# A change to a kernel

A Trainium2 kernel in raw Bass. Each change is traced through the code before it is run; then its result is given, and at the end why.

## The inputs

From the reference program:

~~~python
kernel_name = 'mk_decoder_postln_d2_seqx_r4_3867a3'
~~~

The reference program's inputs, by name, type and shape:

~~~text
x: float32 [4, 512, 512]
ctx_512: float32 [4, 512, 128]
L0_attn_Wq: float32 [512, 512]
L0_attn_bq: float32 [512]
L0_attn_Wk: float32 [512, 512]
L0_attn_bk: float32 [512]
L0_attn_Wv: float32 [512, 512]
L0_attn_bv: float32 [512]
L0_attn_Wo: float32 [512, 512]
L0_attn_bo: float32 [512]
L0_ffn_w_gate: float32 [2048, 512]
L0_ffn_w_up: float32 [2048, 512]
L0_ffn_w_down: float32 [512, 2048]
L1_attn_Wq: float32 [512, 512]
L1_attn_bq: float32 [512]
L1_attn_Wk: float32 [512, 512]
L1_attn_bk: float32 [512]
L1_attn_Wv: float32 [512, 512]
L1_attn_bv: float32 [512]
L1_attn_Wo: float32 [512, 512]
L1_attn_bo: float32 [512]
L1_xattn_Wq: float32 [128, 128]
L1_xattn_Wk: float32 [128, 128]
L1_xattn_gamma_raw: float32 []
L1_ffn_router_w: float32 [16, 512]
L1_ffn_router_bias: float32 [16]
L1_ffn_Wu: float32 [16, 512, 256]
L1_ffn_Wg: float32 [16, 512, 256]
L1_ffn_Wd: float32 [16, 256, 512]
L1_ffn_Su: float32 [1, 512, 512]
L1_ffn_Sg: float32 [1, 512, 512]
L1_ffn_Sd: float32 [1, 512, 512]
~~~

## The kernel

This version passes the check below. Parts that the changes do not touch are left out, as marked.

~~~python
import concourse.bass as bass
from concourse import mybir
from contextlib import ExitStack
F32 = mybir.dt.float32
F32R = mybir.dt.float32r
BF16 = mybir.dt.bfloat16
U32 = mybir.dt.uint32
I32 = mybir.dt.int32
ALU = mybir.AluOpType
ACT = mybir.ActivationFunctionType
AX = mybir.AxisListType
P = 128
NB = 4
S = 512
D = 512
NT = S // P
KC = D // P
BANK = 512
# ... lines 19 to 21 left out
class Steps:
    def __init__(self, eng, sem, turn, per):
        self.eng, self.sem, self.turn, self.per, self.n = eng, sem, turn, per, 0
    def __call__(self, inst):
        self.n += 1
        inst.then_inc(self.sem, 1)
        self.eng.wait_ge(self.sem, self.turn * self.per + self.n)
    def done(self):
        assert self.n == self.per, (self.n, self.per)
# ... lines 31 to 33 left out
    def _():
        nc.clear_and_free_semaphores(taken)
        nc.all_engine_barrier()
    def sem(name):
        taken.append(nc.alloc_semaphore(name=f"{tag}_{name}"))
        return taken[-1]
    return sem
RSTD_STEPS = 25
def rstd_steps(nc, stats, mean, var, y, a):
    v = nc.vector
    even, odd = stats[:, :, 0:3], stats[:, :, 3:6]
    yield v.tensor_tensor(mean, even[:, :, 1], odd[:, :, 1], ALU.add)
    yield v.tensor_tensor(a, even[:, :, 1], odd[:, :, 1], ALU.subtract)
    yield v.tensor_tensor(var, even[:, :, 2], odd[:, :, 2], ALU.add)
    yield v.tensor_scalar(mean, mean, 0.5, None, ALU.mult)
    yield v.tensor_tensor(a, a, a, ALU.mult)
    yield v.tensor_scalar(var, var, 1.0 / D, LN_EPS, ALU.mult, ALU.add)
    yield v.scalar_tensor_tensor(out=var, in0=a, scalar=0.25, in1=var, op0=ALU.mult, op1=ALU.add)
    yield v.tensor_scalar(a.bitcast(I32), var.bitcast(I32), 1, None, ALU.logical_shift_right)
    yield v.tensor_scalar(y.bitcast(I32), a.bitcast(I32), -1.0, 1597463007.0, ALU.mult, ALU.add)
    for _ in range(4):
        yield v.tensor_tensor(a, y, y, ALU.mult)
        yield v.tensor_tensor(a, a, var, ALU.mult)
        yield v.tensor_scalar(a, a, -0.5, 1.5, ALU.mult, ALU.add)
        yield v.tensor_tensor(y, y, a, ALU.mult)
# ... lines 59 to 64 stand in the diff
    yield from rstd_steps(nc, t["stats"][:], t["mean"][:], t["var"][:], t["rstd"][:], t["tmp"][:])
def emit_layernorm(nc, step, z, out, t):
    for inst in moment_steps(nc, t, z):
        step(inst)
    for i in range(NT):
        step(nc.vector.tensor_scalar(out[:, i, :], z[:, i, :], t["mean"][:, i:i + 1], t["rstd"][:, i:i + 1],
                                     ALU.subtract, ALU.mult))
LN_STEPS = RSTD_STEPS + 2 * NT
def ln_scratch(sb, tag):
    return dict(stats=sb(f"{tag}_stats", [P, NT, 6], F32), mean=sb(f"{tag}_mean", [P, NT], F32),
                var=sb(f"{tag}_var", [P, NT], F32), rstd=sb(f"{tag}_rstd", [P, NT], F32),
                tmp=sb(f"{tag}_tmp", [P, NT], F32))
def stage_self_attention(nc, tag, X, C, wts, bias_qk, bias_rows, x_src=None):
# ... lines 78 to 80 left out
    GROUPS = NB * G
    SCALE = HD ** -0.5
    MOMENTS = NT + RSTD_STEPS
    pe, ve, ac, gp = nc.tensor, nc.vector, nc.scalar, nc.gpsimd
    ctx = ExitStack()
    with ctx:
        sb = lambda n, s, d: ctx.enter_context(nc.sbuf_tensor(f"{tag}_{n}", s, d))
        ps = lambda n, s: ctx.enter_context(nc.psum_tensor(f"{tag}_{n}", s, F32))
        sem = own_semaphores(nc, ctx, f"{tag}")
# ... lines 90 to 108 left out
        M = [ps(f"M{i}", [P, 2 * BANK]) for i in range(2)]
        T = ps("T", [P, 2 * BANK])
# ... lines 111 to 122 left out
        shifted = sem("shifted")
        residual, moments, applied, tail = sem("residual"), sem("moments"), sem("applied"), sem("tail")
# ... lines 125 to 180 left out
        block = ctx.enter_context(nc.Block())
        @block.sync
        def _(sp):
            if x_src is not None:
                sp.dma_start(X[:, 0, :, :], x_src[:, 0, :, :]).then_inc(x_in, 16)
            sp.dma_start(WS[0], wts[0]).then_inc(w_in[0], 16)
            sp.dma_start(WS[1], wts[1]).then_inc(w_in[1], 16)
            sp.dma_start(BQK[:], bias_qk).then_inc(b_in, 16)
            sp.dma_start(BR[:], bias_rows).then_inc(b_in, 16)
            for w in range(2, 4):
                sp.wait_ge(w_lo, w - 1)
                sp.dma_start(WS[w % 2], wts[w]).then_inc(w_in[w % 2], 16)
            sp.wait_ge(ones_set, 2)
            for n in range(GROUPS):
                stack(sp, n, (0, 2))
                if x_src is not None and 1 <= n < NB:
                    sp.dma_start(X[:, n, :, :], x_src[:, n, :, :]).then_inc(x_in, 16)
        @block.gpsimd
        def _(pool):
# ... lines 200 to 204 left out
            def apply_norm(b):
                pool.wait_ge(residual, NT * (b + 1))
                pool.wait_ge(moments, MOMENTS * (b + 1))
                for i in range(NT):
                    gp.tensor_scalar(X[:, b, i, :], X[:, b, i, :], ln["mean"][:, i:i + 1], ln["rstd"][:, i:i + 1],
                                     ALU.subtract, ALU.mult).then_inc(applied, 1)
# ... lines 211 to 224 left out
        def _(act):
            act.sem_inc(t_free, 2)
            for x in plan:
# ... lines 228 to 231 left out
                elif x[0] == "M" and x[1] == "xt":
                    half = x[2][1]
                    act.wait_ge(m_full, at["xt", x[2]] + 1)
                    ac.activation(XTH[:, 2 * half:2 * half + 2, :].rearrange("p k s -> p (k s)"),
                                  M[at["xt", x[2]] % 2][:], ACT.Identity).then_inc(hi_done, 1)
                elif x[0] == "M" and x[1] == "qk":
# ... lines 238 to 246 left out
                    ac.activation(HL[:, 1, :], src[:, 0:BANK], ACT.Identity, bias=BQK[:, 0, c:c + 1]).then_inc(qk_hi, 1)
                    act.wait_ge(m_full, at["qk", n] + 1)
                    ac.activation(HL[:, 2, :], src[:, BANK:], ACT.Identity, bias=BQK[:, 1, c:c + 1]).then_inc(qk_hi, 1)
                elif x[0] == "M" and x[1] == "mt":
                    n = x[2]
                    act.wait_ge(m_free, drained("mt", n))
                    act.dma_start(QKS[R:R + 1, n % 2, 0, :, :].bitcast(F32).rearrange("p h (i q) -> p (h i) q", i=NT),
                                  mT[:, :].bitcast(F32)).then_inc(shifted, 16)
                elif x[0] == "S":
# ... lines 256 to 260 left out
                    for k in range(2):
                        bank = slice(BANK * k, BANK * (k + 1))
                        act.wait_ge(t_full, 2 * (5 * n + s) + k + 1)
                        ac.activation(PT[:, s, bank], T[:, bank], ACT.Exp, scale=SCALE).then_inc(t_free, 1)
                elif x[0] == "R":
# ... lines 266 to 270 left out
                    ac.activation(ATH[:, g, :], AQ[:], ACT.Identity).then_inc(at_hi, 1)
        @block.vector
        def _(dve):
            dve.sem_inc(m_free, 2)
            pending = iter(())
            def layernorm_moments(b):
                done = MOMENTS * b
                dve.wait_ge(m_free, drained("out", (b, 1)))
                if b >= 1:
                    dve.wait_ge(applied, NT * b)
# ... lines 281 to 362 left out
            step = Steps(dve, tail, 0, NT)
            for i in range(NT):
                step(ve.tensor_scalar(X[:, b, i, :], X[:, b, i, :], ln["mean"][:, i:i + 1], ln["rstd"][:, i:i + 1],
                                      ALU.subtract, ALU.mult))
            step.done()
        @block.tensor
        def _(t):
# ... lines 370 to 378 left out
            for x in plan:
# ... lines 380 to 458 left out
                elif x[0] == "P":
                    n, part = x[1:]
# ... lines 461 to 482 left out
def stage_cross_attention(nc, X, C, A, FW):
# ... lines 484 to 487 left out
    GROUPS = NB * KV
    STEPS_S = 16
    MOMENTS = NT + RSTD_STEPS
# ... lines 491 to 494 left out
    pe, ve, ac, gp = nc.tensor, nc.vector, nc.scalar, nc.gpsimd
    ctx = ExitStack()
    with ctx:
        sb = lambda n, s, d: ctx.enter_context(nc.sbuf_tensor(f"x0_{n}", s, d))
        ps = lambda n, s: ctx.enter_context(nc.psum_tensor(f"x0_{n}", s, F32))
        sem = own_semaphores(nc, ctx, f"x0")
# ... lines 501 to 519 left out
        cut = sb("cut", [P, 2, 3], F32)
        M = [ps(f"M{i}", [P, 2 * BANK]) for i in range(2)]
        T = [ps(f"T{i}", [P, BANK]) for i in range(3)]
# ... lines 523 to 531 left out
        x_out = sem("x_out")
# ... lines 533 to 536 left out
        shifted = sem("shifted")
        norm = sem("norm")
        added, moments, applied = sem("added"), sem("moments"), sem("applied")
# ... lines 540 to 573 left out
        block = ctx.enter_context(nc.Block())
# ... lines 575 to 667 left out
                gp.tensor_scalar(FW["mean"][:], wall[:, 0, :], 1.0 / (D * FF), FEPS, ALU.mult, ALU.max).then_inc(cut_made, 1)
                pool.wait_ge(cut_made, 1)
                for i, factor in enumerate((0.5, -0.5)):
                    gp.tensor_scalar(cut[:, i, :], FW["mean"][:], factor, None, ALU.mult).then_inc(cut_made, 1)
# ... lines 672 to 694 left out
                    gp.tensor_scalar(X[:, b, i, :], Z[b % 2][:, i, :], ln["mean"][:, i:i + 1], ln["rstd"][:, i:i + 1],
                                     ALU.subtract, ALU.mult).then_inc(applied, 1)
# ... lines 697 to 743 left out
        def _(dve):
# ... lines 745 to 748 left out
            step = Steps(dve, norm, 0, GROUPS + 1 + NT)
            delay, pending = 0, iter(())
            def layernorm_moments(b):
                done = MOMENTS * b
# ... lines 753 to 807 left out
                step(ve.tensor_scalar(X[:, b, i, :], z[:, i, :], ln["mean"][:, i:i + 1], ln["rstd"][:, i:i + 1],
                                      ALU.subtract, ALU.mult))
# ... lines 810 to 866 left out
def stage_ffn(nc, X, C, A, FW):
    F = 2048
    FC = F // P
    NTILE = NB * NT
    QB, EPS = 128.0, 1e-5
    CW = F ** -0.5
    pe, ve, ac, gp = nc.tensor, nc.vector, nc.scalar, nc.gpsimd
    ctx = ExitStack()
    with ctx:
        sb = lambda n, s, d: ctx.enter_context(nc.sbuf_tensor(f"ffn_{n}", s, d))
        ps = lambda n, w: ctx.enter_context(nc.psum_tensor(f"ffn_{n}", [P, w], F32))
        sem = own_semaphores(nc, ctx, f"ffn")
        XF = X[:].rearrange("p b i d -> p (b i) d")
# ... lines 880 to 889 left out
        small = lambda n, w: sb(n, [P, w], F32)
# ... lines 891 to 895 left out
        stats = sb("stats", [P, NTILE, 6], F32)
        mean, var, rstd, tmp = (small(n, NTILE) for n in ("mean", "var", "rstd", "tmp"))
# ... lines 898 to 914 left out
        z_done, stat, norm = sem("z_done"), sem("stat"), sem("norm")
# ... lines 916 to 925 left out
        block = ctx.enter_context(nc.Block())
        @block.sync
        def _(sp):
            sp.dma_start(WG[:].rearrange("p k n -> p (k n)"), FW["scratch"][0].rearrange("p q n -> p (q n)")).then_inc(gate_in, 16)
            sp.dma_start(WU[:].rearrange("p k n -> p (k n)"), FW["scratch"][1].rearrange("p q n -> p (q n)")).then_inc(up_in, 16)
            sp.dma_start(SIGN[:], A["signs"].rearrange("p (c n) -> p c n", c=4)[:, 0:2, 0:2 * P]).then_inc(sign_in, 16)
            sp.dma_start(WD[:].rearrange("p c n -> p (c n)"), FW["scratch"][2].rearrange("p q n -> p (q n)")).then_inc(down_in, 16)
        @block.gpsimd
        def _(pool):
            pool.memset(magic[:], MAGIC).then_inc(ones_set, 1)
            pool.wait_ge(prep, PREP)
            for t in range(NTILE):
                pool.wait_ge(xq_done, t)
                gp.tensor_scalar(XQF[:], XF[:, t, :], xscale[:, t:t + 1], MAGIC, ALU.mult, ALU.add).then_inc(xq1, 1)
                pool.wait_ge(xq1, t + 1)
                if t:
                    pool.wait_ge(xt_full, t)
                gp.tensor_scalar(XQ[:], XQF[:], MAGIC, QB - 1, ALU.subtract, ALU.min).then_inc(xq_done, 1)
        @block.scalar
        def _(act):
# ... lines 946 to 960 left out
            def scale(t, v):
                act.wait_ge(quant, QSTEPS * (t + 1))
                ac.activation(Y[:, HALVES[v]], Y[:, HALVES[v]], ACT.Identity, scale=yscale[:, 0:1],
                              bias=magic[:, 0:1]).then_inc(rounded, 1)
            def step(s):
# ... lines 966 to 994 left out
        def _(dve):
# ... lines 996 to 1005 left out
            def lower(t, v):
                dve.wait_ge(th_hi, 2 * t + v + 1)
                cs = slice(8 * v, 8 * v + 8)
                ve.tensor_tensor(ITL[:, cs, :].rearrange("p c n -> p (c n)"), TT[:],
                                 ITH[:, cs, :].bitcast(F32).rearrange("p c n -> p (c n)"), ALU.subtract).then_inc(th_free, 1)
# ... lines 1011 to 1023 left out
            def clip(t, v):
# ... lines 1025 to 1027 left out
                ve.tensor_scalar(YQ[:, HALVES[v]], Y[:, HALVES[v]], MAGIC, QB - 1, ALU.subtract, ALU.min).then_inc(yq_done, 1)
            def step(s):
# ... lines 1030 to 1059 left out
                if projected(s):
                    t = s - 3
                    dve.wait_ge(d_full, t + 1)
                    ve.scalar_tensor_tensor(out=XF[:, t, :], in0=GU[:, 0:BANK], scalar=deq[:, t:t + 1],
                                            in1=XF[:, t, :], op0=ALU.mult, op1=ALU.add).then_inc(d_free, 1)
# ... lines 1065 to 1078 left out
                if projected(s):
                    t = s - 3
                    dve.wait_ge(d_free, t + 1)
                    ve.bn_stats(stats[:, t, :], XF[:, t, :]).then_inc(stat, 1)
            for s in STEPS_F:
                step(s)
            dve.wait_ge(stat, NTILE)
            fin = Steps(dve, norm, 0, RSTD_STEPS + NTILE)
# ... lines 1087 to 1092 left out
        def _(t_):
# ... lines 1094 to 1162 left out
            def step(s):
# ... lines 1164 to 1189 left out
def stage_graph(nc, X, C, A):
    E, TOPK, HALVINGS = 128, 153, 25
    NTILE = NB * NT
    DVE_TILES = 8
    SCALE = 1.0 / (32 ** 0.5 * 4)
    pe, ve, ac, gp = nc.tensor, nc.vector, nc.scalar, nc.gpsimd
    ctx = ExitStack()
    with ctx:
        sb = lambda n, s, d: ctx.enter_context(nc.sbuf_tensor(f"graph_{n}", s, d))
        ps = lambda n, w: ctx.enter_context(nc.psum_tensor(f"graph_{n}", [P, w], F32))
        sem = own_semaphores(nc, ctx, f"graph")
        XF = X[:].rearrange("p b i d -> p (b i) d")
        small = lambda n, w: sb(n, [P, w], F32)
# ... lines 1203 to 1205 left out
        SIM = sb("SIM", [P, NTILE, S], F32)
        SIGM = sb("SIGM", [P, NT, S], F32)
        L = sb("L", [P, NT, S], F32)
        SUM = sb("SUM", [P, NT, S], F32)
        XS = sb("XS", [P, NT, S], F32)
        seen_v = sb("seen_v", [P, DVE_TILES, S], BF16)
        seen_a = sb("seen_a", [P, NTILE - DVE_TILES, S], BF16)
# ... lines 1213 to 1222 stand in the diff
        def _(sp):
            sp.dma_start(CT[:], A["ctxT"].rearrange("b e s -> e b s")).then_inc(q["loaded"], 16)
            sp.dma_start(WQK[:], A["graph_w"]).then_inc(q["loaded"], 16)
            sp.dma_start(graw[:], A["gamma"]).then_inc(q["loaded"], 16)
        @block.tensor
        def _(t):
            t.wait_ge(q["loaded"], 48)
            with t.Fori(0, NB) as b:
# ... lines 1231 to 1243 left out
            with t.Fori(0, NB) as b:
                t.wait_ge(q["masked"], b * NT + NT)
                for v in range(2):
                    t.wait_ge(q["summed"], b * 2 + v)
                    for j in range(2):
                        i = 2 * v + j
                        for m in range(NT):
                            last = pe.transpose(PP[2 * v][:, BANK * j + P * m:BANK * j + P * (m + 1)],
                                                L[:, m, P * i:P * (i + 1)], C["ident"][:])
                    last.then_inc(q["turned"], 1)
        @block.scalar
        def _(act):
            act.wait_ge(q["loaded"], 48)
            ac.activation(gamma[:], graw[:], ACT.Sigmoid).then_inc(q["gam"], 1)
            with act.Fori(0, NB) as b:
# ... lines 1259 to 1261 left out
                for v in range(2):
                    act.wait_ge(q["sim_full"], b * 2 + v + 1)
                    act.sem_inc(q["between"], 1)
                    ac.activation(SIM[:, bass.ds(b * NT + 2 * v, 2), :].rearrange("p i s -> p (i s)"), PP[1 + v][:],
                                  ACT.Copy, scale=SCALE).then_inc(q["sim_taken"], 1)
            with act.Fori(0, HALVINGS) as n:
                act.wait_ge(q["mid_done"], n + 1)
                for t in range(DVE_TILES, NTILE):
                    inst = ac.activation(seen_a[:, t - DVE_TILES, :], SIM[:, t, :], ACT.Sign, scale=-1.0,
# ... lines 1271 to 1285 stand in the diff
            pre = Steps(dve, q["gam2"], 0, 2)
            pre(ve.tensor_scalar(g2[:], gamma[:], -1.0, 2.0, ALU.mult, ALU.add))
            pre(ve.tensor_scalar(gh[:], gamma[:], 0.5, None, ALU.mult))
            with dve.Fori(0, NB) as b:
                r = Steps(dve, q["ranged"], b, 4)
                for v in range(2):
                    dve.wait_ge(q["sim_taken"], b * 2 + v + 1)
                    sim = SIM[:, bass.ds(b * NT + 2 * v, 2), :]
                    r(ve.tensor_reduce(low[:, bass.ds(b * NT + 2 * v, 2)], sim, AX.X, ALU.min))
                    r(ve.tensor_reduce(width[:, bass.ds(b * NT + 2 * v, 2)], sim, AX.X, ALU.max))
            first = Steps(dve, q["spread"], 0, 2)
            first(ve.tensor_tensor(width[:], width[:], low[:], ALU.subtract))
            first(ve.tensor_scalar(width[:], width[:], 0.5, None, ALU.mult))
            with dve.Fori(0, HALVINGS) as n:
                k = Steps(dve, q["halved"], n, 4)
                ve.tensor_tensor(mid[:], low[:], width[:], ALU.add).then_inc(q["mid_done"], 1)
                dve.wait_ge(q["mid_done"], n + 1)
                for t in range(DVE_TILES):
                    inst = ve.tensor_scalar(seen_v[:, t, :], SIM[:, t, :], mid[:, t:t + 1], 0.0, ALU.is_ge, ALU.add,
# ... lines 1305 to 1309 left out
                dve.wait_ge(q["counted_a"], n + 1)
                k(ve.scalar_tensor_tensor(out=take[:, DVE_TILES:], in0=count[:, DVE_TILES:],
                                          scalar=S + 1.5 - 2 * TOPK, in1=width[:, DVE_TILES:],
                                          op0=ALU.is_le, op1=ALU.mult))
# ... lines 1314 to 1329 stand in the diff
                    dve.wait_ge(q["summed"], b * 2 + v + 1)
                    for j in range(2):
                        i = 2 * v + j
                        dve.wait_ge(q["xs"], b * NT + i + 1)
                        ve.scalar_tensor_tensor(out=XF[:, b * NT + i, :], in0=SUM[:, i, :], scalar=gh[:, 0:1],
# ... lines 1335 to 1348 stand in the diff
    with ctx:
        T = {}
        def keep(n, shape, dtype):
            T[n] = ctx.enter_context(nc.sbuf_tensor(f"moe_{n}", shape, dtype))
        keep("share", [P, 2, NTILE], F32)
        keep("slot", [P, 2, NTILE], U32)
        keep("slot_token", [P, SLOT_TILES], U32)
        keep("weight_row", [P, SLOT_TILES], U32)
        dram = lambda n, shape, dt: nc.dram_tensor(f"moe_{n}", shape, dt, kind="Internal").ap()
        T["x_rows"] = dram("x_rows", (NTILE * P, D), F32)
        T["y_rows"] = dram("y_rows", (SLOT_TILES * P, D), F32)
# ... lines 1360 to 1366 stand in the diff
    ctx = ExitStack()
    with ctx:
        sb = lambda n, s, d: ctx.enter_context(nc.sbuf_tensor(f"share_{n}", s, d))
        ps = lambda n, w: ctx.enter_context(nc.psum_tensor(f"share_{n}", [P, w], F32))
        sem = own_semaphores(nc, ctx, f"share")
        XF = X[:].rearrange("p b i d -> p (b i) d")
# ... lines 1373 to 1417 left out
        block = ctx.enter_context(nc.Block())
        @block.sync
        def _(sp):
            sp.dma_start(RW[:], A["router_wT"].rearrange("(k p) e -> p k e", p=P)).then_inc(q["router_in"], 16)
            sp.dma_start(RB[:], A["router_b"]).then_inc(q["router_in"], 16)
            for j in range(2):
                sp.dma_start(RAW[:, j, :], A["experts"][NE + j]).then_inc(q["w_in"], 16)
            sp.dma_start(T["x_rows"].rearrange("(t p) d -> p t d", p=P), XF).then_inc(q["copied"], 16)
            sp.wait_ge(q["made"], 8)
            sp.dma_start(T["table"].rearrange("(p t) o -> p (t o)", p=P), zero[:]).then_inc(q["zeroed"], 16)
            sp.wait_ge(q["copied"], 16)
            sp.wait_ge(q["scattered"], 16 * 2 * NTILE)
            sp.dma_start(T["slot_token"][:], T["table"].rearrange("(p t) o -> p (t o)", p=P)).then_inc(q["table_in"], 16)
            sp.wait_ge(q["table_in"], 16)
        @block.gpsimd
        def _(pool):
            IMP = dict(allow_small_or_imprecise_dtypes=True)
            pool.iota(IOTA[:], pattern=[[0, NTILE], [1, NE]], base=0, channel_multiplier=0, **IMP).then_inc(q["made"], 1)
            pool.iota(token_id[:], pattern=[[P, NTILE]], base=0, channel_multiplier=1).then_inc(q["made"], 1)
            pool.iota(tile_no[:], pattern=[[1, SLOT_TILES]], base=0, channel_multiplier=0, **IMP).then_inc(q["made"], 1)
            pool.iota(row[:], pattern=[[0, 1]], base=0, channel_multiplier=1, **IMP).then_inc(q["made"], 1)
            pool.memset(ones[:], 1.0).then_inc(q["made"], 1)
            pool.memset(first[:], 0.0).then_inc(q["made"], 1)
            pool.memset(zero[:], 0).then_inc(q["made"], 1)
            pool.wait_ge(q["made"], 7)
            pool.affine_select(out=earlier[:], in_=ones[:], compare_op=ALU.is_gt, fill=0.0,
                               base=0, pattern=[[1, P]], channel_multiplier=-1).then_inc(q["made"], 1)
            pool.wait_ge(q["made"], 8)
            pool.wait_ge(q["zeroed"], 16)
            pool.wait_ge(q["routed"], ROUTE)
            for t in range(NTILE):
                for k in range(2):
                    pool.indirect_dma_start(out=T["table"], out_offset=bass.IndirectOffsetOnAxis(place[:, k, t:t + 1], 0),
                                            in_=token_id[:, t:t + 1], in_offset=None).then_inc(q["scattered"], 16)
            pool.wait_ge(q["scattered"], 16 * 2 * NTILE)
        @block.scalar
        def _(act):
            act.sem_inc(q["y_full"], DONE0)
            act.wait_ge(q["router_in"], 32)
            ac.activation(RWH[:], RW[:], ACT.Copy).then_inc(q["router_hi"], 1)
            for n in range(2 * NB):
                b, kk = n // 2, n % 2
                act.wait_ge(q["xt_full"], n + 1)
                ac.activation(XTH[:, 2 * kk:2 * kk + 2, S * b:S * (b + 1)], UG[n % 2][:].rearrange("p (k s) -> p k s", k=2),
                              ACT.Copy).then_inc(q["xt_hi"], 1)
            act.wait_ge(q["routed"], 4)
            ac.activation(EX[:], EX[:], ACT.Exp).then_inc(q["ex_done"], 1)
            act.wait_ge(q["w_in"], 32)
            with act.Fori(0, 2) as j:
                act.wait_ge(q["y_full"], j * (4 * NB) + DONE0)
                act.sem_inc(q["between"], 1)
                ac.activation(WH[:], RAW[:, bass.ds(j, 1), :].rearrange("p o w -> p (o w)"), ACT.Copy).then_inc(q["w_hi"], 1)
                for m in range(NB):
                    for h in range(2):
                        act.wait_ge(q["ug_full"], j * (2 * NB) + 2 * m + h + 1)
                        ac.activation(SU[:, h, :], UG[h][:, 0:BANK], ACT.Silu).then_inc(q["silu_done"], 1)
                    for h in range(2):
                        act.wait_ge(q["ug_free"], j * (2 * NB) + 2 * m + h + 1 + UG0)
                        ac.activation(HH[:, m % 2, h, :], H[:, h, :], ACT.Copy).then_inc(q["h_hi"], 1)
        @block.vector
        def _(dve):
            dve.wait_ge(q["router_hi"], 1)
            ve.tensor_tensor(RWL[:], RW[:], RWH[:].bitcast(F32), ALU.subtract).then_inc(q["router_lo"], 1)
            for n in range(2 * NB):
# ... lines 1482 to 1484 left out
                ve.tensor_tensor(XTL[:, 2 * kk:2 * kk + 2, cs], UG[n % 2][:].rearrange("p (k s) -> p k s", k=2),
                                 XTH[:, 2 * kk:2 * kk + 2, cs].bitcast(F32), ALU.subtract).then_inc(q["xt_lo"], 1)
# ... lines 1487 to 1489 left out
            spread = lambda col: col.to_broadcast([P, NTILE, NE])
# ... lines 1491 to 1538 left out
            dve.sem_inc(q["ug_free"], UG0)
            dve.sem_inc(q["h_lo"], H0)
            dve.sem_inc(q["y_free"], Y0)
            def gather(j, m):
                for i in range(NT):
                    dve.wait_ge(q["y_full"], j * (4 * NB) + 4 * m + i + 1 + DONE0)
                    ve.tensor_tensor(XF[:, m * NT + i, :], Y[i // 2][:, BANK * (i % 2):BANK * (i % 2 + 1)],
                                     XF[:, m * NT + i, :], ALU.add).then_inc(q["y_free"], 1)
            dve.wait_ge(q["copied"], 16)
            with dve.Fori(0, 2) as j:
                dve.wait_ge(q["w_hi"], j + 1)
                ve.tensor_tensor(WL[:], RAW[:, bass.ds(j, 1), :].rearrange("p o w -> p (o w)"), WH[:].bitcast(F32),
                                 ALU.subtract).then_inc(q["w_lo"], 1)
                for m in range(NB):
# ... lines 1553 to 1557 left out
                    for h in range(2):
                        u = 2 * m + h
                        dve.wait_ge(q["h_hi"], j * (2 * NB) + u + 1)
                        ve.tensor_tensor(HL[:, m % 2, h, :], H[:, h, :], HH[:, m % 2, h, :].bitcast(F32),
                                         ALU.subtract).then_inc(q["h_lo"], 1)
# ... lines 1563 to 1625 left out
def run_slots(nc, X, C, A, T, F, SLOT_TILES):
# ... lines 1627 to 1629 left out
    pe, ve, ac, gp = nc.tensor, nc.vector, nc.scalar, nc.gpsimd
    ctx = ExitStack()
    with ctx:
        sb = lambda n, s, d: ctx.enter_context(nc.sbuf_tensor(f"slots_{n}", s, d))
        ps = lambda n, w: ctx.enter_context(nc.psum_tensor(f"slots_{n}", [P, w], F32))
        sem = own_semaphores(nc, ctx, f"slots")
# ... lines 1636 to 1660 left out
        block = ctx.enter_context(nc.Block())
# ... lines 1662 to 1672 left out
        def _(pool):
            def fetch(t, i):
                i = i % RING
                pool.indirect_dma_start(out=XG[i], out_offset=None, in_=T["x_rows"],
                                        in_offset=bass.IndirectOffsetOnAxis(PICK[i][:, 0:1], 0)).then_inc(x_in[i], 16)
                pool.indirect_dma_start(out=RAW[i], out_offset=None, in_=weights,
                                        in_offset=bass.IndirectOffsetOnAxis(PICK[i][:, 1:2], 0)).then_inc(w_in[i], 16)
            def rest(t, i):
                pool.wait_ge(q["up_hi"], 2 * t + 2)
                gp.tensor_tensor(WL[i % 2][:, PARTS[1]], RAW[i % RING][:, PARTS[1]],
                                 WH[i % 2][:, PARTS[1]].bitcast(F32), ALU.subtract).then_inc(q["up_lo_pool"], 1)
# ... lines 1684 to 1687 left out
            def step(t, i):
                if has(t, 0, SLOT_TILES - RING):
                    pool.wait_ge(q["picked"], t + RING)
                    if has(t, 1, SLOT_TILES):
                        if not isinstance(t, int):
                            pool.sem_inc(q["between"], 1)
                        pool.wait_ge(q["down_lo"], t)
                        if not isinstance(t, int):
                            pool.sem_inc(q["between"], 1)
                        pool.wait_ge(q["up_lo_pool"], t)
                    if not isinstance(t, int):
                        pool.sem_inc(q["between"], 1)
                    fetch(t + RING - 1, i + RING - 1)
                if has(t, 0, SLOT_TILES - 2):
                    rest(t + 1, i + 1)
            run(pool, step)
        @block.sync
        def _(sp):
            def step(t, i):
                if has(t, 1, SLOT_TILES):
                    sp.wait_ge(q["y_taken"], t)
                    if not isinstance(t, int):
                        sp.sem_inc(q["between"], 1)
                    n = (i - 1) % RING
                    rows = slice(P * (t - 1), P * t) if isinstance(t, int) else bass.ds((t - 1) * P, P)
                    sp.dma_start(T["y_rows"][rows], YS[n]).then_inc(y_out[n], 16)
            run(sp, step)
            for n in range(RING):
                sp.wait_ge(y_out[n], 16 * TURNS)
        @block.scalar
        def _(act):
            def turned(t, i):
                act.wait_ge(q["xt_full"], t + 1)
                ac.activation(XTH[i % 2], XT[:], ACT.Copy).then_inc(q["x_hi"], 1)
            def up_weights(t, i, turn):
                act.wait_ge(w_in[i % RING], turn * 16 + 16)
                if has(t, 2, SLOT_TILES):
                    act.wait_ge(q["u_full"], t - 1)
                for part in PARTS:
                    ac.activation(WH[i % 2][:, part], RAW[i % RING][:, part], ACT.Copy).then_inc(q["up_hi"], 1)
            up_weights(0, 0, 0)
            turned(0, 0)
            def step(t, i):
                turn = t // RING if isinstance(t, int) else None
                if has(t, 0, SLOT_TILES - 2):
                    if turn is not None:
                        nxt = (t + 1) // RING
                        act.wait_ge(w_in[(i + 1) % RING], nxt * 16 + 16)
                    else:
                        act.wait_ge(w_in[(i + 1) % RING], (t - i) * (16 // RING) + (16 if i + 1 < RING else 32))
                    if has(t, 1, SLOT_TILES):
                        act.wait_ge(q["u_full"], t)
                    for part in PARTS:
                        ac.activation(WH[(i + 1) % 2][:, part], RAW[(i + 1) % RING][:, part],
                                      ACT.Copy).then_inc(q["up_hi"], 1)
                if has(t, 1, SLOT_TILES):
                    act.wait_ge(q["ht_full"], t)
                    ac.activation(HH[:], HT[:, 0:F], ACT.Copy).then_inc(q["h_hi"], 1)
                if has(t, 0, SLOT_TILES - 2):
                    turned(t + 1, i + 1)
                if has(t, 0, SLOT_TILES - 1):
                    act.wait_ge(q["u_full"], t + 1)
                    ac.activation(SU[i % 2], U[i % 2][:, 0:F], ACT.Silu).then_inc(q["silu_done"], 1)
                    if has(t, 2, SLOT_TILES):
                        act.wait_ge(q["y_full"], t - 1)
                    ac.activation(WH[i % 2][:, DOWN], RAW[i][:, DOWN], ACT.Copy).then_inc(q["down_hi"], 1)
            run(act, step)
        @block.vector
        def _(dve):
# ... lines 1757 to 1761 left out
            def turned_rest(t, i):
                dve.wait_ge(q["x_hi"], t + 1)
                ve.tensor_tensor(XTL[i % 2], XT[:], XTH[i % 2].bitcast(F32), ALU.subtract).then_inc(q["x_lo"], 1)
            def up_rest(t, i):
                dve.wait_ge(q["up_hi"], 2 * t + 1)
                ve.tensor_tensor(WL[i % 2][:, PARTS[0]], RAW[i % RING][:, PARTS[0]],
                                 WH[i % 2][:, PARTS[0]].bitcast(F32), ALU.subtract).then_inc(q["up_lo"], 1)
# ... lines 1769 to 1772 left out
            def step(t, i):
# ... lines 1774 to 1777 left out
                if has(t, 1, SLOT_TILES):
                    dve.wait_ge(q["h_hi"], t)
                    ve.tensor_tensor(HL[:], HT[:, 0:F], HH[:].bitcast(F32), ALU.subtract).then_inc(q["h_lo"], 1)
# ... lines 1781 to 1794 left out
                if has(t, 0, SLOT_TILES - 1):
                    dve.wait_ge(q["down_hi"], t + 1)
                    ve.tensor_tensor(WL[i % 2][:, DOWN], RAW[i][:, DOWN], WH[i % 2][:, DOWN].bitcast(F32),
                                     ALU.subtract).then_inc(q["down_lo"], 1)
            run(dve, step)
        @block.tensor
        def _(t_):
# ... lines 1802 to 1809 left out
            def step(t, i):
# ... lines 1811 to 1839 left out
                if has(t, 1, SLOT_TILES):
# ... lines 1841 to 1846 left out
                    for hp, wp in ((HH, WH[r]), (HL, WH[r]), (HH, WL[r])):
                        for h in range(2):
                            last = pe.matmul(Y[r][:], hp[:, P * h:P * (h + 1)], wp[:, UGW + D * h:UGW + D * (h + 1)],
                                             start=(n == 0), stop=(n == 5))
# ... lines 1851 to 1859 stand in the diff
        sem = own_semaphores(nc, ctx, f"combine")
# ... lines 1861 to 1868 stand in the diff
        def _(pool):
            for t in range(NTILE):
                if t >= RING:
                    pool.wait_ge(added, 2 * (t - RING) + 2)
                for k in range(2):
                    pool.indirect_dma_start(out=YG[t % RING][:, k, :], out_offset=None, in_=T["y_rows"],
                                            in_offset=bass.IndirectOffsetOnAxis(T["slot"][:, k, t:t + 1], 0)
# ... lines 1876 to 1895 stand in the diff
             identb=sb("identb", [P, P], BF16),
             mask_qk=sb("mask_qk", [P, P], F32R), mask_kq=sb("mask_kq", [P, P], F32R))
    with ExitStack() as c2:
# ... lines 1899 to 1901 left out
        block = c2.enter_context(nc.Block())
        @block.gpsimd
        def _(pool):
            pool.memset(C["ident"][:], 0.0).then_inc(made, 1)
            pool.memset(mk[:], 0.0).then_inc(made, 1)
            pool.wait_ge(made, 2)
            pool.affine_select(out=C["ident"][:], in_=C["ident"][:], compare_op=ALU.not_equal, fill=1.0,
                               base=0, pattern=[[-1, P]], channel_multiplier=1).then_inc(made, 1)
            pool.affine_select(out=mk[:, 0, :], in_=mk[:, 0, :], compare_op=ALU.is_ge, fill=NEG,
                               base=0, pattern=[[-1, P]], channel_multiplier=1).then_inc(made, 1)
            pool.affine_select(out=mk[:, 1, :], in_=mk[:, 1, :], compare_op=ALU.is_ge, fill=NEG,
                               base=0, pattern=[[1, P]], channel_multiplier=-1).then_inc(made, 1)
        @block.vector
        def _(dve):
            dve.wait_ge(made, 5)
            nc.vector.tensor_copy(C["identr"][:], C["ident"][:])
            nc.vector.tensor_copy(C["identb"][:], C["ident"][:])
            nc.vector.tensor_copy(C["mask_qk"][:], mk[:, 0, :])
            nc.vector.tensor_copy(C["mask_kq"][:], mk[:, 1, :])
    return C
def store_x(nc, X, out):
    with nc.semaphore("x_out") as x_out, nc.Block() as block:
        @block.sync
        def _(sp):
            sp.dma_start(out, X[:]).then_inc(x_out, 16)
            sp.wait_ge(x_out, 16)
def build(nc, A, out, stages="ABFCEM"):
    ctx = ExitStack()
# ... lines 1930 to 1935 stand in the diff
                  mean=ctx.enter_context(nc.sbuf_tensor("ffn_wmean", [P, 3], F32)),
                  chunks=ffn_weight_chunks(A))
        for s in stages:
            if s in "AC":
                l = "L0_attn" if s == "A" else "L1_attn"
                stage_self_attention(nc, l, X, C, [A[f"{l}_W{w}T"].rearrange("(k p) n -> p k n", p=P) for w in "qkvo"],
                                     A[f"{l}_bqk"], A[f"{l}_rows"], x_src if s == "A" else None)
            if s == "B":
                stage_cross_attention(nc, X, C, A, FW)
            if s == "F":
                stage_ffn(nc, X, C, A, FW)
# ... lines 1947 to 1954 stand in the diff
    as_np = {k: np.asarray(v) for k, v in inputs.items()}
    A["x"] = as_np["x"]
    for l in ("L0_attn", "L1_attn"):
# ... lines 1958 to 1965 left out
    for _ in range(6):
# ... lines 1967 to 1993 left out
~~~

## The check

Each version is built for the chip and then run in the instruction-level simulator with its race detector on. The run must end, and the outputs must be finite and agree with the reference within bounds. A version can fail by a data race, a semaphore race, a deadlock, NaN or inf, wrong values, a read of memory that it has not written, or a refusal by the build. The simulator fills memory that was never written with NaN and refuses most reads of bytes that still belong to an earlier tile.

## Change 1, to the kernel above

~~~diff
--- before.py
+++ after.py
@@ -59,6 +59,8 @@
 def emit_rstd(nc, step, stats, mean, var, y, a):
     for inst in rstd_steps(nc, stats, mean, var, y, a):
         step(inst)
+def emit_shift(nc, step, mean, rstd, shift):
+    step(nc.vector.scalar_tensor_tensor(out=shift, in0=mean, scalar=-1.0, in1=rstd, op0=ALU.mult, op1=ALU.mult))
 def moment_steps(nc, t, z):
     for i in range(NT):
         yield nc.vector.bn_stats(t["stats"][:, i, :], z[:, i, :])
@@ -1213,10 +1215,11 @@
         graw, gamma, g2, gh = (small(n, 1) for n in ("graw", "gamma", "g2", "gh"))
         low, width, mid, count, take = (small(n, NTILE) for n in ("low", "width", "mid", "count", "take"))
         stats = sb("stats", [P, NTILE, 6], F32)
-        mean, var, rstd, tmp = (small(n, NTILE) for n in ("mean", "var", "rstd", "tmp"))
+        mean, var, rstd, tmp, shift = (small(n, NTILE) for n in ("mean", "var", "rstd", "tmp", "shift"))
+        EARLY = NTILE - NT
         PP = [ps(f"P{i}", 2 * BANK) for i in range(4)]
         names = ("loaded qk_full qk_taken sim_full sim_taken ranged mid_done counted_v counted_a gam gam2 "
-                 "sigm xs masked turned summed spread halved z_done stat norm between")
+                 "sigm xs masked turned summed spread halved z_done stat norm shifted applied between")
         q = {n: sem(n) for n in names.split()}
         block = ctx.enter_context(nc.Block())
         @block.sync
@@ -1271,15 +1274,25 @@
                                          bias=mid[:, t:t + 1], accum_out=count[:, t:t + 1])
                 inst.then_inc(q["counted_a"], 1)
             act.wait_ge(q["gam2"], 2)
-            with act.Fori(0, NB) as b:
-                act.wait_ge(q["masked"], b * NT)
-                act.sem_inc(q["between"], 1)
+            def norm_tile(t):
+                ac.activation(XF[:, t, :], XF[:, t, :], ACT.Identity, scale=rstd[:, t:t + 1],
+                              bias=shift[:, t:t + 1]).then_inc(q["applied"], 1)
+            for b in range(NB):
+                if b:
+                    act.wait_ge(q["masked"], b * NT)
                 for i in range(NT):
                     ac.activation(SIGM[:, i, :], SIM[:, b * NT + i, :], ACT.Sigmoid).then_inc(q["sigm"], 1)
-                act.wait_ge(q["z_done"], b * NT)
-                act.sem_inc(q["between"], 1)
+                if b:
+                    act.wait_ge(q["z_done"], b * NT)
                 for i in range(NT):
                     ac.activation(XS[:, i, :], XF[:, b * NT + i, :], ACT.Identity, scale=g2[:, 0:1]).then_inc(q["xs"], 1)
+            act.wait_ge(q["shifted"], 1)
+            for t in range(EARLY):
+                norm_tile(t)
+            act.wait_ge(q["shifted"], 2)
+            for t in range(EARLY, EARLY + NT // 2):
+                norm_tile(t)
+            act.wait_ge(q["applied"], EARLY + NT // 2)
         @block.vector
         def _(dve):
             dve.wait_ge(q["gam"], 1)
@@ -1314,16 +1327,27 @@
                 k(ve.tensor_tensor(low[:], low[:], take[:], ALU.add))
                 k(ve.tensor_scalar(width[:], width[:], 0.5, None, ALU.mult))
                 k.done()
-            with dve.Fori(0, NB) as b:
-                dve.wait_ge(q["turned"], b * 2)
+            def moments(part, lo, hi):
+                dve.wait_ge(q["stat"], hi)
+                fin = Steps(dve, q["norm"], 0, (RSTD_STEPS - NT + 1) * (part + 1))
+                fin.n = (RSTD_STEPS - NT + 1) * part
+                cut = lambda a: a[:, lo:hi]
+                emit_rstd(nc, fin, stats[:, lo:hi, :], cut(mean), cut(var), cut(rstd), cut(tmp))
+                emit_shift(nc, fin, cut(mean), cut(rstd), cut(shift))
+                dve.sem_inc(q["shifted"], 1)
+            for b in range(NB):
+                if b:
+                    dve.wait_ge(q["turned"], b * 2)
                 for i in range(NT):
                     dve.wait_ge(q["sigm"], b * NT + i + 1)
-                    ve.scalar_tensor_tensor(out=L[:, i, :], in0=SIM[:, b * NT + i, :], scalar=low[:, bass.ds(b * NT + i, 1)],
+                    ve.scalar_tensor_tensor(out=L[:, i, :], in0=SIM[:, b * NT + i, :], scalar=low[:, b * NT + i:b * NT + i + 1],
                                             in1=SIGM[:, i, :], op0=ALU.is_ge, op1=ALU.mult).then_inc(q["masked"], 1)
+                if b == NB - 1:
+                    moments(0, 0, EARLY)
                 for v in range(2):
                     dve.wait_ge(q["turned"], b * 2 + v + 1)
                     dve.wait_ge(q["masked"], b * NT + NT)
-                    if v == 0:
+                    if v == 0 and b:
                         dve.wait_ge(q["z_done"], b * NT)
                     ve.tensor_tensor(SUM[:, 2 * v:2 * v + 2, :].rearrange("p i s -> p (i s)"), PP[2 * v][:],
                                      L[:, 2 * v:2 * v + 2, :].rearrange("p i s -> p (i s)"), ALU.add).then_inc(q["summed"], 1)
@@ -1335,14 +1359,12 @@
                                                 in1=XS[:, i, :], op0=ALU.mult, op1=ALU.add).then_inc(q["z_done"], 1)
                         dve.wait_ge(q["z_done"], b * NT + i + 1)
                         ve.bn_stats(stats[:, b * NT + i, :], XF[:, b * NT + i, :]).then_inc(q["stat"], 1)
-            dve.wait_ge(q["stat"], NTILE)
-            fin = Steps(dve, q["norm"], 0, RSTD_STEPS + NTILE)
-            emit_rstd(nc, fin, stats[:], mean[:], var[:], rstd[:], tmp[:])
-            for t in range(NTILE):
-                fin(ve.tensor_scalar(XF[:, t, :], XF[:, t, :], mean[:, t:t + 1], rstd[:, t:t + 1],
-                                     ALU.subtract, ALU.mult))
-            fin.done()
-def stage_experts(nc, X, C, A):
+            moments(1, EARLY, NTILE)
+            last = Steps(dve, q["between"], 0, NT // 2)
+            for t in range(EARLY + NT // 2, NTILE):
+                last(ve.tensor_scalar(XF[:, t, :], XF[:, t, :], mean[:, t:t + 1], rstd[:, t:t + 1],
+                                      ALU.subtract, ALU.mult))
+def stage_experts(nc, X, C, A, out):
     NE, F, NTILE = 16, 256, NB * NT
     SLOT_TILES = 2 * NTILE + NE
     ctx = ExitStack()
@@ -1360,7 +1382,7 @@
         T["table"] = dram("table", (P * SLOT_TILES, 1), U32)
         route_and_share(nc, X, C, A, T, NE, F, SLOT_TILES)
         run_slots(nc, X, C, A, T, F, SLOT_TILES)
-        combine_slots(nc, X, T)
+        combine_slots(nc, X, T, out)
 def route_and_share(nc, X, C, A, T, NE, F, SLOT_TILES):
     NTILE = NB * NT
     pe, ve, ac, gp = nc.tensor, nc.vector, nc.scalar, nc.gpsimd
@@ -1851,9 +1873,10 @@
                             n += 1
                     last.then_inc(q["y_full"], 1)
             run(t_, step)
-def combine_slots(nc, X, T):
+def combine_slots(nc, X, T, out):
     NTILE, RING = NB * NT, 4
-    ve = nc.vector
+    EARLY = NTILE - NT
+    ve, ac = nc.vector, nc.scalar
     ctx = ExitStack()
     with ctx:
         sb = lambda n, s, d: ctx.enter_context(nc.sbuf_tensor(f"combine_{n}", s, d))
@@ -1861,8 +1884,9 @@
         XF = X[:].rearrange("p b i d -> p (b i) d")
         YG = [sb(f"YG{i}", [P, 2, D], F32) for i in range(RING)]
         stats = sb("stats", [P, NTILE, 6], F32)
-        mean, var, rstd, tmp = (sb(n, [P, NTILE], F32) for n in ("mean", "var", "rstd", "tmp"))
-        added, stat, norm = sem("added"), sem("stat"), sem("norm")
+        mean, var, rstd, tmp, shift = (sb(n, [P, NTILE], F32) for n in ("mean", "var", "rstd", "tmp", "shift"))
+        added, stat, norm, shifted = sem("added"), sem("stat"), sem("norm"), sem("shifted")
+        applied_a, applied_v, x_out = sem("applied_a"), sem("applied_v"), sem("x_out")
         y_in = [sem(f"y_in{i}") for i in range(RING)]
         block = ctx.enter_context(nc.Block())
         @block.gpsimd
@@ -1876,20 +1900,48 @@
                                             ).then_inc(y_in[t % RING], 16)
         @block.vector
         def _(dve):
+            def moments(part, lo, hi):
+                dve.wait_ge(stat, hi)
+                fin = Steps(dve, norm, 0, (RSTD_STEPS - NT + 1) * (part + 1))
+                fin.n = (RSTD_STEPS - NT + 1) * part
+                cut = lambda a: a[:, lo:hi]
+                emit_rstd(nc, fin, stats[:, lo:hi, :], cut(mean), cut(var), cut(rstd), cut(tmp))
+                emit_shift(nc, fin, cut(mean), cut(rstd), cut(shift))
+                dve.sem_inc(shifted, 1)
             for t in range(NTILE):
+                if t == EARLY:
+                    moments(0, 0, EARLY)
                 dve.wait_ge(y_in[t % RING], 32 * (t // RING + 1))
                 for k in range(2):
                     ve.scalar_tensor_tensor(out=XF[:, t, :], in0=YG[t % RING][:, k, :], scalar=T["share"][:, k, t:t + 1],
                                             in1=XF[:, t, :], op0=ALU.mult, op1=ALU.add).then_inc(added, 1)
                     dve.wait_ge(added, 2 * t + k + 1)
                 ve.bn_stats(stats[:, t, :], XF[:, t, :]).then_inc(stat, 1)
-            dve.wait_ge(stat, NTILE)
-            fin = Steps(dve, norm, 0, RSTD_STEPS + NTILE)
-            emit_rstd(nc, fin, stats[:], mean[:], var[:], rstd[:], tmp[:])
-            for t in range(NTILE):
-                fin(ve.tensor_scalar(XF[:, t, :], XF[:, t, :], mean[:, t:t + 1], rstd[:, t:t + 1],
-                                     ALU.subtract, ALU.mult))
-            fin.done()
+            moments(1, EARLY, NTILE)
+            for t in range(EARLY + NT // 2, NTILE):
+                ve.tensor_scalar(XF[:, t, :], XF[:, t, :], mean[:, t:t + 1], rstd[:, t:t + 1],
+                                 ALU.subtract, ALU.mult).then_inc(applied_v, 1)
+        @block.scalar
+        def _(act):
+            def norm_tile(t):
+                ac.activation(XF[:, t, :], XF[:, t, :], ACT.Identity, scale=rstd[:, t:t + 1],
+                              bias=shift[:, t:t + 1]).then_inc(applied_a, 1)
+            act.wait_ge(shifted, 1)
+            for t in range(EARLY):
+                norm_tile(t)
+            act.wait_ge(shifted, 2)
+            for t in range(EARLY, EARLY + NT // 2):
+                norm_tile(t)
+        @block.sync
+        def _(sp):
+            for b in range(NB - 1):
+                sp.wait_ge(applied_a, NT * (b + 1))
+                sp.dma_start(out[:, b, :, :], X[:, b, :, :]).then_inc(x_out, 16)
+            sp.wait_ge(applied_a, EARLY + NT // 2)
+            sp.dma_start(out[:, NB - 1, 0:NT // 2, :], X[:, NB - 1, 0:NT // 2, :]).then_inc(x_out, 16)
+            sp.wait_ge(applied_v, NT // 2)
+            sp.dma_start(out[:, NB - 1, NT // 2:, :], X[:, NB - 1, NT // 2:, :]).then_inc(x_out, 16)
+            sp.wait_ge(x_out, 16 * (NB + 1))
 def make_constants(nc, ctx):
     sb = lambda n, s, d: ctx.enter_context(nc.sbuf_tensor(n, s, d))
     C = dict(ident=sb("ident", [P, P], F32), identr=sb("identr", [P, P], F32R),
@@ -1930,6 +1982,7 @@
     with ctx:
         X = ctx.enter_context(nc.sbuf_tensor("X", [P, NB, NT, D], F32))
         x_src = A["x"].rearrange("b (i p) d -> p b i d", p=P)
+        out_rows = out.rearrange("b (i p) d -> p b i d", p=P)
         C = make_constants(nc, ctx)
         FW = dict(scratch=[nc.dram_tensor(f"ffn_w{w}", (P, 4, 2048), BF16, kind="Internal").ap() for w in range(3)],
                   sums=nc.dram_tensor("ffn_sums", (P, 3), F32, kind="Internal").ap(),
@@ -1947,8 +2000,9 @@
             if s == "E":
                 stage_graph(nc, X, C, A)
             if s == "M":
-                stage_experts(nc, X, C, A)
-        store_x(nc, X, out.rearrange("b (i p) d -> p b i d", p=P))
+                stage_experts(nc, X, C, A, out_rows)
+        if "M" not in stages:
+            store_x(nc, X, out_rows)
 def layout(inputs):
     import numpy as np
     A = {}
~~~

### Trace

1. Hunks in order.
 - A new helper `emit_shift` writes shift = -mean*rstd, as one VectorE step.
 - Graph allocations: a fifth [P, 16] fp32 tile `shift`, `EARLY` = 16 - 4 = 12, and new semaphores `shifted` and `applied`.
 - Graph ScalarE: `Fori` becomes a Python loop with static slices. Waits at b = 0 and the `between` increments there are dropped, and `norm_tile` is added for t = 0..13.
 - Graph VectorE: the loop is unrolled, `moments(0, 0, 12)` is added at b = 3, and `moments(1, 12, 16)` plus tiles 14 and 15 come after the loop. `fin.done()` goes.
 - `stage_experts` and `combine_slots` take `out`. Combine gains the same split, a ScalarE block and a sync block that stores X.
 - `build` makes `out_rows` and calls `store_x` only without stage M.

2. Helper legality. `emit_shift` has in0 = mean[:, lo:hi], in1 = rstd[:, lo:hi] and an immediate -1.0, all fp32 in SBUF and all starting at partition 0. `norm_tile` gives ScalarE a [P, 1] scale and a [P, 1] bias, which ACTIVATE takes as per-partition pointers: out = rstd*x + shift = (x - mean)*rstd. The operands are sound. Growth is 64 bytes per partition in each stage.

3. Do the unrolled graph loops lose an ordering? The dropped waits at b = 0 were for values 0 and never blocked.
 - At b = 1, ScalarE waits `masked` >= 4 before rewriting SIGM and `z_done` >= 4 before rewriting XS.
 - VectorE at b = 1 waits `turned` >= 2 before rewriting L. Its own SUM reads of L were passed through the PSUM-sum's `summed` waits.
 - At b = 3 the values are 12, 12 and 6.
 - For SUM, `if v == 0 and b:` waits `z_done` >= 4b.
 
 The slice `low[:, b * NT + i:b * NT + i + 1]` covers the same bytes as the former `bass.ds`. Nothing is lost.

4. Can `moments(0, 0, 12)` deadlock? It waits `stat` >= 12, and the trips b = 0, 1, 2 each issue four `bn_stats`, so 12 are already queued. ScalarE at b = 3 needs `masked` >= 12 and `z_done` >= 12, both from earlier trips, then waits `shifted` >= 1. TensorE needs `masked` >= 16, whose increments are issued before `moments(0)`. No cycle.

5. Does ScalarE normalising tiles 0..11 collide with VectorE at b = 3? VectorE then writes XF tiles 12..15 and stats[:, 12:16], while ScalarE touches XF 0..11 and columns 0..11 of rstd and shift. The `bn_stats` reads of tiles 0..11 are finished by the `stat` wait. The bytes are disjoint.

6. The step count inside `moments`. The class issues an instruction, adds one to the semaphore and waits:
 `self.eng.wait_ge(self.sem, self.turn * self.per + self.n)`.
 With turn 0, the wait target is simply n. How many steps run per call? `rstd_steps` yields nine instructions before its loop (mean, a, var, mean, a, var, var, a, y) and then 4 * 4 = 16, so 25, which equals `RSTD_STEPS = 25`. `emit_shift` adds one: 26.

7. The base used for part 1 is `fin.n = (RSTD_STEPS - NT + 1) * part` = (25 - 4 + 1) * 1 = 22. Does `RSTD_STEPS` perhaps include NT `bn_stats`? `LN_STEPS = RSTD_STEPS + 2 * NT` counts them separately (4 `bn_stats`, 25, 4 applications), and `MOMENTS = NT + RSTD_STEPS` does so again. The removed `Steps(dve, q["norm"], 0, RSTD_STEPS + NTILE)` with `done()` ran `emit_rstd` plus 16 applications, confirming 25. So 22 is four short of 26, and no `done()` is called to assert it.

8. Part 0 by hand: n starts at 0; step 1 takes `norm` to 1 and waits for 1; step 26 waits for 26. All of part 0 is ordered, and `shifted` becomes 1 after shift has landed. Correct.

9. Part 1 by hand: `norm` is 26 at entry and n = 22.
 - Step 1 writes mean[:, 12:16]; its increment will give 27, but the wait is `norm` >= 23, already true.
 - Step 2 writes tmp and waits for 24; true.
 - Step 3 writes var and waits for 25; true.
 - Step 4, `tensor_scalar(mean, mean, 0.5, ...)`, reads the mean that step 1 wrote. No wait between them requires 27.
 - Step 4's wait is 26, true at entry; step 5 squares tmp, written by step 2 (increment 28), again with no wait covering it.
 - In general step k waits only for completion of step k - 4.
 - Step 8 writes tmp from var, and step 9 reads tmp directly: after step 8 the wait is 30, which is step 4's increment.
 - In the Newton rounds `a = y*y`, `a = a*var`, `a = -0.5a + 1.5` and `y = y*a` are directly consecutive dependent steps, each unwaited.

10. Does VectorE's queue order close this? The Trainium skill's VectorE page says the drain between operations does not make a same-engine read-after-write safe, with stale data measured where no semaphore stands between two consecutive operations. Starting in order is therefore not enough, and steps 8 and 9 are unordered accesses to tmp[:, 12:16].

11. The same shortfall crosses engines. The last step of part 1 is emit_shift with n = 48, waiting `norm` >= 48, while its own increment gives 52. So `dve.sem_inc(q["shifted"], 1)` can run with steps 23..26 still pending: the last writes of tmp, rstd and shift. It is a sequencer increment, not one attached to the producer. ScalarE then passes `act.wait_ge(q["shifted"], 2)` and reads rstd[:, 12:14] and shift[:, 12:14] for tiles 12 and 13. Nothing orders VectorE's writes before those reads. The VectorE application of tiles 14 and 15 reads rstd the same way.

12. `last = Steps(dve, q["between"], 0, NT // 2)`: ScalarE's first loop added 2 per trip over NB = 4 trips, so `between` stands at 8 by then. The waits for 1 and 2 pass at once and prove nothing about tiles 14 and 15. Those ScalarE increments precede the `sim_taken` updates that VectorE has long since waited on. Whether the block's end drains VectorE is in unprinted code. This comes after step 9's fault.

13. Combine repeats 22 * part and the same early `shifted` increment, so it would fail in the same way. Its stores are well gated: `applied_a` >= 4, 8, 12, then 14, and `applied_v` >= 2; five DMAs give 80, matching `16 * (NB + 1)`. `applied_a` counts ScalarE completions in order. The `x_rows` and `y_rows` traffic is untouched.

14. Weighing. Every earlier access in the graph stage is ordered. The first fault met is in `moments(1, EARLY, NTILE)`: the base 22 in place of 26 makes each wait four increments stale, so dependent VectorE steps on mean, tmp, var and rstd have no ordering, followed by the unordered ScalarE reads of rstd and shift. This holds on every schedule for the detector, since the waits are met before the producing instruction completes. Stale or unwritten shift values could also give wrong numbers or NaN, and the vacuous `between` wait is secondary. The forecast is a data race in the graph stage.

Verdict before the run: it fails with a data race (chance of passing: 3 in 100).

### Result

The version failed with a data race.

~~~text
RaceCondition: Single-core race (core 0)
READ(graph_mean) without proper synchronization with prior op WRITE(graph_mean) which is DVE instruction #2152, but this READ is only synchronized with DVE instructions through #2151.
Prior Instruction I-20003 : DVE TensorTensor wait:S[graph_stat]>=16 out=[dt.float32@graph_mean_set+12:[[16, 128], [1, 4]]] in=[dt.float32@graph_stats_set+73:[[96, 128], [6, 4]], dt.float32@graph_stats_set+76:[[96, 128], [6, 4]]] op=AluOpType.add  update:S[graph_norm]++1
Current Instruction I-20009 : DVE TensorScalarPtr wait:S[graph_norm]>=25 out=[dt.float32@graph_mean_set+12:[[16, 128], [1, 4]]] in=[dt.float32@graph_mean_set+12:[[16, 128], [1, 4]], 0.5] op0=AluOpType.mult reverse0=False op1=AluOpType.bypass reverse1=False apply_transpose=False is_tensor_scalar_addr=False is_scalar_tensor_tensor=False is_tensor_tensor_scan=False negate_second_output=False  update:S[graph_norm]++1
~~~

## Trying a fix

Step 9 found it: I-20003 is part 1's first step, raising `graph_norm` from 26 to 27; I-20009, step 4, rereads `graph_mean` columns 12 to 15 behind only `>=25`. Combine repeats the base (step 13); step 12's `between` waits are equally empty and move to `norm`.

~~~diff
--- before.py
+++ after.py
@@ -1330,6 +1330,6 @@
             def moments(part, lo, hi):
                 dve.wait_ge(q["stat"], hi)
-                fin = Steps(dve, q["norm"], 0, (RSTD_STEPS - NT + 1) * (part + 1))
-                fin.n = (RSTD_STEPS - NT + 1) * part
+                fin = Steps(dve, q["norm"], 0, (RSTD_STEPS + 1) * (part + 1))
+                fin.n = (RSTD_STEPS + 1) * part
                 cut = lambda a: a[:, lo:hi]
                 emit_rstd(nc, fin, stats[:, lo:hi, :], cut(mean), cut(var), cut(rstd), cut(tmp))
@@ -1361,5 +1361,6 @@
                         ve.bn_stats(stats[:, b * NT + i, :], XF[:, b * NT + i, :]).then_inc(q["stat"], 1)
             moments(1, EARLY, NTILE)
-            last = Steps(dve, q["between"], 0, NT // 2)
+            last = Steps(dve, q["norm"], 0, 2 * (RSTD_STEPS + 1) + NT // 2)
+            last.n = 2 * (RSTD_STEPS + 1)
             for t in range(EARLY + NT // 2, NTILE):
                 last(ve.tensor_scalar(XF[:, t, :], XF[:, t, :], mean[:, t:t + 1], rstd[:, t:t + 1],
@@ -1903,6 +1904,6 @@
             def moments(part, lo, hi):
                 dve.wait_ge(stat, hi)
-                fin = Steps(dve, norm, 0, (RSTD_STEPS - NT + 1) * (part + 1))
-                fin.n = (RSTD_STEPS - NT + 1) * part
+                fin = Steps(dve, norm, 0, (RSTD_STEPS + 1) * (part + 1))
+                fin.n = (RSTD_STEPS + 1) * part
                 cut = lambda a: a[:, lo:hi]
                 emit_rstd(nc, fin, stats[:, lo:hi, :], cut(mean), cut(var), cut(rstd), cut(tmp))
~~~

Part 1 now starts at 26, so its waits run from 27 to 52, each for the step just issued, and `shifted` rises only after the shift has landed. Tiles 14 and 15 wait for 53 and 54, which only VectorE's own steps reach. No tile or semaphore is added. The remaining risk is a fault that the graph race hid, most likely in combine's split or its stores; their printed counts agree, so a pass is likely. Chance of passing: 90 in 100.

The patched version passed the check.

The run confirms that the corrected base clears the race in the graph stage, and that combine's same arithmetic passes (not run on a chip). The patch cures the fault: each step of part 1 again waits for its own increment. Only that restores lost order between steps; moving tiles 14 and 15 from `between` to `norm` was not tested alone, so its need is not proven. It gives up no part of the change.

## Why change 1 failed

The race detector decides it: issue order on VectorE does not make a same-engine read-after-write safe without a wait that covers the write or an explicit drain; the Trainium skill's VectorE page likewise says that the drain between operations does not make it safe. Before the change one `Steps` counted from 0 and `fin.done()` asserted the total. In the page's measured cases one intervening operation removed the hazard, and the reported pair has two. Directly consecutive pairs such as steps 8 and 9 have none, so a chip is likely harmed (not run).

The trace in hindsight. The forecast was right. Steps 6, 7 and 9 decided it, and they hold. Step 12's "stands at 8" counts only the printed `between` increments; lines 1259 to 1261 and others are left out, so 8 is a lower bound, which still makes the waits for 1 and 2 vacuous. The failing run did not report those waits; the patched version replaces them. Step 11's early `shifted` and step 13's combine copy are removed by the repair; the failing run reported neither.

To carry over. When a step counter is resumed by hand across several calls on one semaphore, count the instructions one call issues and check that the resumed base equals the value the semaphore really holds, above all where the assertion on the count has been dropped.
